# A change to a kernel

A Trainium2 kernel in raw Bass. Each change is traced through the code before it is run; then its result is given, and at the end why.

## The inputs

From the reference program:

~~~python
kernel_name = 'mk_cond_seq_d4_seqx_r4_8f9353'
~~~

The reference program's inputs, by name, type and shape:

~~~text
x: float32 [8, 512, 256]
cond_2048: float32 [8, 512]
itok_S_0_1023: int32 [512]
mask_BxSx1_fk1: float32 [8, 512, 1]
mask_BxS_ff1: float32 [8, 512]
L0_cond_ln_w: float32 [256]
L0_cond_ln_b: float32 [256]
L0_cond_Wq: float32 [256, 256]
L0_cond_bq: float32 [256]
L0_cond_Wk: float32 [256, 256]
L0_cond_bk: float32 [256]
L0_cond_Wv: float32 [256, 256]
L0_cond_bv: float32 [256]
L0_cond_W_emb: float32 [512, 512]
L0_cond_b_emb: float32 [512]
L0_cond_ln2_w: float32 [256]
L0_cond_ln2_b: float32 [256]
L0_cond_W_out: float32 [256, 256]
L0_cond_b_out: float32 [256]
L1_cond_ln_g: float32 [256]
L1_cond_ln_b: float32 [256]
L1_cond_ada_w: float32 [768, 512]
L1_cond_ada_b: float32 [768]
L1_cond_in_proj_w: float32 [1024, 256]
L1_cond_conv_w: float32 [512, 4]
L1_cond_conv_b: float32 [512]
L1_cond_x_proj_w: float32 [96, 512]
L1_cond_dt_proj_w: float32 [512, 64]
L1_cond_dt_proj_b: float32 [512]
L1_cond_A_log: float32 [512, 16]
L1_cond_D_param: float32 [512]
L1_cond_out_proj_w: float32 [256, 512]
L2_cond_norm_w: float32 [256]
L2_cond_norm_b: float32 [256]
L2_cond_q_w: float32 [256, 256]
L2_cond_q_b: float32 [256]
L2_cond_k_w: float32 [256, 256]
L2_cond_k_b: float32 [256]
L2_cond_v_w: float32 [256, 256]
L2_cond_v_b: float32 [256]
L2_cond_emb_w: float32 [512, 512]
L2_cond_emb_b: float32 [512]
L2_cond_sb_norm_w: float32 [256]
L2_cond_sb_norm_b: float32 [256]
L2_cond_out_w: float32 [256, 256]
L2_cond_out_b: float32 [256]
L3_cond_W_ada: float32 [512, 768]
L3_cond_b_ada: float32 [768]
L3_cond_gamma: float32 [256]
L3_cond_beta: float32 [256]
L3_cond_W_in: float32 [256, 1024]
L3_cond_conv_w: float32 [512, 1, 4]
L3_cond_conv_b: float32 [512]
L3_cond_W_xp: float32 [512, 96]
L3_cond_W_dt: float32 [64, 512]
L3_cond_b_dt: float32 [512]
L3_cond_A_log: float32 [512, 16]
L3_cond_D_param: float32 [512]
L3_cond_W_out: float32 [512, 256]
~~~

## The kernel

This version passes the check below. Parts that the changes do not touch are left out, as marked.

~~~python
from contextlib import ExitStack
import numpy as np
import concourse.bass as bass
from concourse import mybir
F32 = mybir.dt.float32
I32 = mybir.dt.int32
BF16 = mybir.dt.bfloat16
ALU = mybir.AluOpType
ACT = mybir.ActivationFunctionType
AX = mybir.AxisListType
P = 128
B, T, D = 8, 512, 256
TB = T // P
DH = D // P
# ... lines 15 to 20 left out
DI = 512
JB = DI // P
N = 16
R = 64
XD = R + 2 * N
TAPS = 4
# ... lines 27 to 40 left out
NVEC = _at
# ... lines 42 to 45 left out
def vec(tile, name):
    a, n = VEC_LAYOUT[name]
    return tile[:, a:a + n]
class Chain:
    def __init__(self, eng, sem, per, b):
        self.eng, self.sem, self.per, self.base, self.n = eng, sem, per, b * per, 0
# ... lines 52 to 69 left out
def linear_attention(nc, io, keep):
    with ExitStack() as ctx:
        sb = lambda name, shape: ctx.enter_context(nc.sbuf_tensor("l0_" + name, shape, F32))
        sems = Semaphores(nc, ctx)
        sem = lambda name: sems("l0_" + name)
        pb = lambda name: ctx.enter_context(nc.psum_tensor("l0_" + name, [P, 2, T], F32))
        vecs, ident, ones, eps, coef = (keep[k] for k in ("vecs", "ident", "ones", "eps", "coef"))
# ... lines 77 to 88 left out
        x_in = sb("x_in", [P, 2, TB, D])
        xn = sb("xn", [P, TB, D])
        xnT = sb("xnT", [P, DH, T])
        stats, moments, rstd = sb("stats", [P, TB, 6]), sb("moments", [P, TB, 2]), sb("rstd", [P, TB])
# ... lines 93 to 105 left out
        w_in, x_ld, heads_ok, stored = sem("w_in"), [sem("x_ld_even"), sem("x_ld_odd")], sem("heads_ok"), keep["x1_stored"]
        moments_ok, rstd_ok, xn_ok, xn_tr, xnT_ok = sem("moments"), sem("rstd"), sem("xn"), sem("xn_tr"), sem("xnT")
# ... lines 108 to 117 left out
        st_ok, qmax_ok, qsum_ok, qinv_ok, kinv_ok, st2_ok, ln_a, ln_b = (
            sem("st"), sem("qmax"), sem("qsum"), sem("qinv"), sem("kinv"), sem("st2"), sem("ln_a"), sem("ln_b"))
# ... lines 120 to 139 left out
        with nc.Block("layer0") as block:
# ... lines 141 to 327 left out
            def _(act):
# ... lines 329 to 335 left out
                def ln_rstd(b, mom, mom_ok, out, step, ok):
                    act.wait_ge(mom_ok, b + 1)
                    act.activation(out[:], mom[:, :, 1], ACT.Ln, bias=eps[:]).then_inc(step, 1)
                    act.wait_ge(step, b + 1)
                    act.activation(out[:], out[:], ACT.Exp, scale=-0.5).then_inc(ok, 1)
# ... lines 341 to 347 left out
                def body(b, p, has_prev, has_next):
# ... lines 349 to 351 left out
                    for h in range(DH):
                        last = act.activation(xnT[:, h, :], ps_t[:, h, :], ACT.Identity, scale=vec(vecs, "L0_ln_w")[:, h:h + 1],
                                              bias=vec(vecs, "L0_ln_b")[:, h:h + 1])
# ... lines 355 to 392 left out
            def _(pe):
# ... lines 394 to 409 left out
                def cond_turn(name):
                    for part in range(2 * DH):
                        first = part if name in ("L0", "L2") else (part + DH) % (2 * DH)
# ... lines 413 to 500 left out
UNITS = N * JB
DA_RING, DBU_RING, H_RING = 8, 3, 16
SUM_LAG = 9
EXP_LN = "natural_log_exp_and_others"
CREDIT = 8
# ... lines 506 to 512 stand in the diff
    if s >= DBU_RING:
        return DBU_RING
    return next(d for d in range(1, UNITS + 1) if d > s and dbu_slot(s - d + UNITS) == dbu_slot(s))
def h_slot(s):
    return s % H_RING
def mamba(nc, io, keep, layer, src, dst, gathered):
    pre = f"l{layer}_"
    L = f"L{layer}"
    li = STYLE.index(L)
    with ExitStack() as ctx:
        sb = lambda name, shape, dt=F32: ctx.enter_context(nc.sbuf_tensor(pre + name, shape, dt))
        sems = Semaphores(nc, ctx)
        sem = lambda name: sems(pre + name)
        vecs, ident, eps, coef = (keep[k] for k in ("vecs", "ident", "eps", "coef"))
        w_in, w_x, w_dt, w_out = sb("w_in", [P, DH, 2 * DI]), sb("w_x", [P, JB, XD]), sb("w_dt", [R, DI]), sb("w_out", [P, JB, D])
        gate = sb("gate", [P, 2, D])
        a_neg = sb("a_neg", [P, JB * N])
        x_in = sb("x_in", [P, TB, D])
        stats, moments, rstd = sb("stats", [P, TB, 6]), sb("moments", [P, TB, 2]), sb("rstd", [P, TB])
        modT = sb("modT", [P, DH, T])
        conv_in = sb("conv_in", [P, JB, T + TAPS - 1])
        work = sb("work", [P, JB, T])
        u = sb("u", [P, JB, T])
        z = sb("z", [P, 2, TB, DI])
        x_dbl = sb("x_dbl", [XD, 2, T])
        dt_in = conv_in[:, :, TAPS - 1:]
        dt = sb("dt", [P, 2, JB, T])
        duT = sb("duT", [P, 2, TB, DI])
        b_tok = sb("b_tok", [P, 2, TB, N])
# ... lines 542 to 548 stand in the diff
        res = sb("res", [P, TB, D])
        x_loads = TB if gathered else 1
        res_steps = OUT_PARTS
        idx = idx_x = y_rows = None
        if gathered:
# ... lines 554 to 556 left out
        ps_y = ctx.enter_context(nc.psum_tensor(pre + "ps_y", [P, JB, T], F32))
        ps_dbu = ctx.enter_context(nc.psum_tensor(pre + "ps_dbu", [P, DBU_RING, T], F32))
        misc = ctx.enter_context(nc.psum_tensor(pre + "misc", [P, T], F32))
        w_ld, a_exp_ok, pad_ok, x_ld, idx_ld, idx_ok = sem("w_ld"), sem("a_exp"), sem("pad"), sem("x_ld"), sem("idx_ld"), sem("idx_ok")
        mom_ok, rstd_ok, xn_ok, xn_tr, mod_ok = sem("mom"), sem("rstd"), sem("xn"), sem("xn_tr"), sem("mod")
        in_mm, xc_ok, conv_ok, z_ok, u_ok, xd_mm, xd_ok, b_tr, b_ok = (
            sem("in_mm"), sem("xc"), sem("conv"), sem("z"), sem("u"), sem("xd_mm"), sem("xd"), sem("b_tr"), sem("b"))
        dt_mm, dti_ok, ln_ok, dt_ok, du_ok, duT_tr, duT_ok = (
            sem("dt_mm"), sem("dti"), sem("ln"), sem("dt"), sem("du"), sem("duT_tr"), sem("duT"))
# ... lines 566 to 576 stand in the diff
        def first(b):
            return isinstance(b, int) and b == 0
        def early(b):
            return isinstance(b, int) and b < 2
        def bank(b, use, i=0):
            if not first(b):
                return misc[:]
            if use in ("x", "dt", "du"):
# ... lines 585 to 590 stand in the diff
            with eng.Fori(0, 2) as two:
                body(two * 2 + 1, 1, True, True, True)
                body(two * 2 + 2, 0, True, True, True)
            body(B - 3, (B - 3) % 2, True, True, True)
            body(B - 2, (B - 2) % 2, True, True, False)
            body(B - 1, (B - 1) % 2, True, False, False)
        passed_v, passed_p = sem("passed_v"), sem("passed_p")
        with nc.Block(f"layer{layer}") as block:
            @block.sync
            def _(sp):
# ... lines 601 to 603 left out
                def load_x(b):
                    if not gathered:
                        if not first(b):
                            sp.wait_ge(xn_tr, b * DH)
                        sp.dma_start(x_in[:], rows_of(src, b)).then_inc(x_ld, 16)
# ... lines 609 to 617 left out
                def gate_load(b, p):
                    if not early(b):
                        sp.wait_ge(og_ok, b * OUT_PARTS - OUT_PARTS)
                    sp.dma_start(gate[:, p, :], io["gates"][(0 if layer == 1 else 1), bass.ds(b, 1), :].to_broadcast([P, D])).then_inc(gate_ld, 16)
                def res_load(b):
                    sp.wait_ge(stored, b * 16 + 16)
                    sp.dma_start(res[:], rows_of(src, b)).then_inc(res_ld, 16)
                def out(b):
# ... lines 626 to 645 stand in the diff
                    gate_load(b, p)
                def y_store(b, p, tp):
                    sp.wait_ge(og_ok, b * OUT_PARTS + tp + 1)
                    sp.dma_start(y_dram[p][tp * 2 * P:(tp + 1) * 2 * P, :].rearrange("(k p) d -> p k d", p=P), og[:, tp, :, :]).then_inc(y_st, 16)
                sp.sem_inc(stored, 16)
                sp.sem_inc(y_st, 16)
                load_x(0)
                for tile, name in ((w_in, "w_in"), (w_x, "w_x"), (w_dt, "w_dt"), (w_out, "w_out")):
# ... lines 654 to 666 left out
            @block.scalar
            def _(act):
                act.preload_act_table_set(EXP_LN)
                act.activation(a_neg[:], vec(vecs, L + "_A_log"), ACT.Exp).then_inc(a_exp_ok, 1)
                act.wait_ge(a_ok, 1)
# ... lines 672 to 684 stand in the diff
                                   bias=coef[:, li, 1, half, bass.ds(b, 1)]).then_inc(mod_ok, 1)
                def x_part(b, j):
                    act.wait_ge(in_mm, b * JB + j + 1)
                    act.activation(conv_in[:, j, TAPS - 1:], bank(b, "x", j), ACT.Copy).then_inc(xc_ok, 1)
                def z_part(b, p, t):
                    act.wait_ge(z_mm, b * TB + t + 1)
# ... lines 691 to 697 stand in the diff
                        act.wait_ge(sum_ok, b * UNITS - UNITS + JB + H_RING)
                    act.activation(u[:], work[:], ACT.Silu).then_inc(u_ok, 1)
                def silu_z(b, p):
                    act.wait_ge(z_ok, b * TB + TB)
                    act.activation(z[:, p, :, :], z[:, p, :, :], ACT.Silu).then_inc(zs_ok, 1)
                def turned(b, j):
                    act.wait_ge(y_tr, b * JB + j + 1)
                    act.activation(y[:, j, :], misc[:], ACT.Copy).then_inc(yd_ok, 1)
                def xd(b, p):
                    act.wait_ge(xd_mm, b + 1)
# ... lines 708 to 717 stand in the diff
                def softplus_log(b, j):
                    act.wait_ge(dt_exp, b * JB + j + 1)
                    act.activation(work[:, j, :], work[:, j, :], ACT.Ln, bias=1.0).then_inc(ln_ok, 1)
                def du_tok(b, p, t):
# ... lines 722 to 745 stand in the diff
                        act.wait_ge(scan_ok, b * UNITS + s + 1 - DA_RING + CREDIT)
                        act.activation(dA[:, s % DA_RING, :], dt[:, p, j, :], ACT.Exp, scale=a_neg[:, j * N + n:j * N + n + 1]).then_inc(da_ok, 1)
                        if n + 1 < N:
                            if j == 0:
                                act.wait_ge(dbu_ok, b * UNITS + n * JB + CREDIT)
# ... lines 751 to 770 stand in the diff
            @block.vector
            def _(dve):
                dve.memset(conv_in[:, :, 0:TAPS - 1], 0.0).then_inc(pad_ok, 1)
                dve.sem_inc(scan_ok, CREDIT)
# ... lines 775 to 796 stand in the diff
                        dve.wait_ge(xc_ok, b * JB + j + 1)
                        if j == 0 and not first(b):
                            dve.wait_ge(dt_ok, b * JB)
# ... lines 800 to 811 stand in the diff
                def y_gate(b, p, j):
                    dve.wait_ge(sum_ok, b * UNITS + UNITS - JB + j + 1 + H_RING)
                    if j == 0:
                        dve.wait_ge(out_mm, b * OUT_PARTS + 1)
                        dve.wait_ge(zs_ok, b + 1)
                    dve.tensor_tensor(y[:, j, :].rearrange("p (t c) -> p t c", c=P), ps_y[:, j, :].rearrange("p (t c) -> p t c", c=P),
                                      z[:, p, :, j * P:(j + 1) * P], ALU.mult).then_inc(y_ok, 1)
                def out_gate(b, p, tp):
                    dve.wait_ge(out_mm, b * OUT_PARTS + tp + 2)
                    dve.wait_ge(res_ok, b * res_steps + CREDIT)
                    if tp == 0:
                        dve.wait_ge(gate_ld, b * 16 + 16)
# ... lines 824 to 837 stand in the diff
                            post_step(s, b - 1, 1 - p)
                        dve.wait_ge(da_ok, b * UNITS + s + 1)
                        dve.wait_ge(dbu_ok, b * UNITS + s + 1 + CREDIT)
                        dve.wait_ge(sum_ok, b * UNITS + s + 1)
# ... lines 842 to 850 stand in the diff
                for j in range(JB):
                    y_gate(B - 1, (B - 1) % 2, j)
                for s in range(UNITS):
                    post_step(s, B - 1, (B - 1) % 2)
            @block.gpsimd
            def _(pool):
# ... lines 857 to 860 left out
                def next_rows(b):
                    pool.wait_ge(xn_tr, b * DH)
                    pool.sem_inc(passed_p, 1)
                    pool.tensor_scalar(idx_x[:], idx_x[:], float(T), None, ALU.add).then_inc(idx_ok, 1)
                def gather_x(b, t):
                    if t == 0 and not first(b):
                        pool.wait_ge(idx_ok, b)
                        pool.sem_inc(passed_p, 1)
                    pool.indirect_dma_start(x_in[:, t, :], None, src[:, :], bass.IndirectOffsetOnAxis(ap=idx_x[:, t:t + 1], axis=0)).then_inc(x_ld, 16)
# ... lines 870 to 880 stand in the diff
                        pool.wait_ge(res_ld, b * 16 + 16)
                    pool.tensor_tensor(res[:, 2 * tp:2 * tp + 2, :], res[:, 2 * tp:2 * tp + 2, :], og[:, tp, :, :], ALU.add).then_inc(res_ok, 1)
                def gather_y(b, p, t):
                    if t == 0:
                        pool.wait_ge(y_st, b * OUT_PARTS * 16 + OUT_PARTS * 16 + 16)
                        pool.wait_ge(res_ok, b * OUT_PARTS + CREDIT)
                        pool.sem_inc(passed_p, 1)
                    pool.indirect_dma_start(y_rows[:, t, :], None, y_dram[p], bass.IndirectOffsetOnAxis(ap=idx[:, t:t + 1], axis=0)).then_inc(yr_ld, 16)
                def residual_rows(b, tp):
                    pool.wait_ge(yr_ld, (b * TB + TB) * 16)
                    if tp == 0:
                        pool.wait_ge(res_ld, b * 16 + 16)
                    pool.tensor_tensor(res[:, 2 * tp:2 * tp + 2, :], res[:, 2 * tp:2 * tp + 2, :], y_rows[:, 2 * tp:2 * tp + 2, :], ALU.add).then_inc(res_ok, 1)
# ... lines 894 to 924 stand in the diff
                        gather_y(B - 1, (B - 1) % 2, t)
                    for tp in range(OUT_PARTS):
                        residual_rows(B - 1, tp)
                else:
                    for tp in range(OUT_PARTS):
                        residual(B - 1, tp)
            @block.tensor
            def _(pe):
# ... lines 933 to 935 left out
                def xn_half(b, half):
                    pe.wait_ge(xn_ok, b + 1)
                    if first(b):
                        pass
                    elif half:
                        pe.wait_ge(mod_ok, b * DH + 1)
                    else:
                        pe.wait_ge(z_ok, b * TB)
# ... lines 944 to 987 stand in the diff
                        last = pe.matmul(bank(b, "xd")[0:XD, :], w_x[:, k, :], u[:, k, :], start=(k == 0), stop=(k == JB - 1), skip_group_check=True)
                    if half:
                        last.then_inc(xd_mm, 1)
                def b_turn(b, p):
                    pe.wait_ge(xd_ok, b + 1)
                    for t in range(TB):
                        last = pe.transpose(misc[:, t * XD:(t + 1) * XD], x_dbl[:, p, t * P:(t + 1) * P], ident[0:XD, 0:XD])
                    last.then_inc(b_tr, 1)
                def dt_proj(b, p, j):
                    if first(b):
                        pass
# ... lines 999 to 1016 stand in the diff
                def out_proj(b, t):
                    tp, i = t // 2, t % 2
                    if i:
# ... lines 1020 to 1058 stand in the diff
                        if s >= SUM_LAG:
                            sum_states(b, s - SUM_LAG)
                        elif has_post:
                            sum_states(b - 1, UNITS - SUM_LAG + s)
                        if j == 0:
                            pe.wait_ge(dub_ok, b * N + n + 1)
                        pe.wait_ge(scan_ok, b * UNITS + s + 1 - dbu_back(s) + CREDIT)
# ... lines 1066 to 1080 stand in the diff
                for j in range(JB):
                    y_turn(B - 1, j, False)
                for t in range(TB):
                    out_proj(B - 1, t)
        sems.clear(f"layer{layer}_clear")
# ... lines 1086 to 1098 left out
def softmax_attention(nc, io, keep):
    with ExitStack() as ctx:
        sb = lambda name, shape, dt=F32: ctx.enter_context(nc.sbuf_tensor("l2_" + name, shape, dt))
        sems = Semaphores(nc, ctx)
        sem = lambda name: sems("l2_" + name)
        vecs, ident, ones, eps, coef = (keep[k] for k in ("vecs", "ident", "ones", "eps", "coef"))
# ... lines 1105 to 1109 left out
        x_in = sb("x_in", [P, TB, D])
        xnT = sb("xnT", [P, DH, T])
        stats, moments, rstd = sb("stats", [P, TB, 6]), sb("moments", [P, TB, 2]), sb("rstd", [P, TB])
# ... lines 1113 to 1129 left out
        ps_y = ctx.enter_context(nc.psum_tensor("l2_ps_y", [P, T], F32))
# ... lines 1131 to 1133 left out
        w_ld, fill_ok, mask_ok, mask_p1, mask_p2, mask_p3, mask_st = (
            sem("w_ld"), sem("fill"), sem("mask"), sem("mask_p1"), sem("mask_p2"), sem("mask_p3"), sem("mask_st"))
        x_ld, mom_ok, rstd_ok, xn_ok, xn_tr, xnT_ok = sem("x_ld"), sem("mom"), sem("rstd"), sem("xn"), sem("xn_tr"), sem("xnT")
# ... lines 1137 to 1139 left out
        s_mm, smax_ok, m_tr, m1_ok, mr_ok, m2p_ok, m3_ok, exp_mm, exp_ok, pv_ok, yt_ok, y_tr, y_ok, inv_ok = (
# ... lines 1141 to 1145 left out
        st_ok, ln_a, ln_b, passed, passed_p = sem("st"), sem("ln_a"), sem("ln_b"), sem("passed"), sem("passed_p")
# ... lines 1147 to 1153 left out
        def first(b):
            return isinstance(b, int) and b == 0
# ... lines 1156 to 1167 left out
        with nc.Block("layer2") as block:
            @block.sync
            def _(sp):
                sp.sem_inc(stored, 16)
                def load_x(b):
                    if not first(b):
                        sp.wait_ge(xn_tr, b * DH)
                    sp.dma_start(x_in[:], rows_of(io["x2"], b)).then_inc(x_ld, 16)
# ... lines 1176 to 1286 left out
                def ln_stats(b, t2):
                    if t2 == 0:
                        dve.wait_ge(x_ld, b * 16 + 16)
                    for t in (2 * t2, 2 * t2 + 1):
                        last = dve.bn_stats(stats[:, t, :], x_in[:, t, :])
                    if t2:
                        last.then_inc(st_ok, 1)
                def ln_moments(b):
                    dve.wait_ge(st_ok, b + 1)
                    dve.sem_inc(passed, 1)
                    for t in range(TB):
                        last = dve.bn_aggr(moments[:, t, :], stats[:, t, :])
                    last.then_inc(mom_ok, 1)
                def ln_apply(b, t2):
                    if t2 == 0:
                        dve.wait_ge(rstd_ok, b + 1)
                    for t in (2 * t2, 2 * t2 + 1):
                        last = dve.tensor_scalar(x_in[:, t, :], x_in[:, t, :], moments[:, t, 0:1], rstd[:, t:t + 1], ALU.subtract, ALU.mult)
                    if t2:
                        last.then_inc(xn_ok, 1)
# ... lines 1307 to 1447 left out
                def ln_rstd(b, mom, mom_sem, out, step, ok):
                    act.wait_ge(mom_sem, b + 1)
                    act.activation(out[:], mom[:, :, 1], ACT.Ln, bias=eps[:]).then_inc(step, 1)
                    act.wait_ge(step, b + 1)
                    act.activation(out[:], out[:], ACT.Exp, scale=-0.5).then_inc(ok, 1)
# ... lines 1453 to 1533 left out
                def xn_half(b, h):
                    pe.wait_ge(xn_ok, b + 1)
                    take(halves[h], xnT_ok, b * DH + h + 1)
                    for t in range(TB):
                        last = pe.transpose(halves[h][:, t * P:(t + 1) * P], x_in[:, t, h * P:(h + 1) * P], ident[:])
                    last.then_inc(xn_tr, 1)
# ... lines 1540 to 1686 left out
def build(nc, io):
    with ExitStack() as ctx:
        sb = lambda name, shape: ctx.enter_context(nc.sbuf_tensor(name, shape, F32))
        keep = {
            "vecs": sb("vecs", [P, NVEC]),
            "ident": sb("ident", [P, P]),
# ... lines 1693 to 1695 left out
            "x1_stored": [ctx.enter_context(nc.semaphore(f"x1_stored_{p}")) for p in ("even", "odd")],
# ... lines 1697 to 1708 left out
    vecs = np.zeros((P, NVEC), np.float32)
# ... lines 1710 to 1775 left out
~~~

## The check

Each version is built for the chip and then run in the instruction-level simulator with its race detector on. The run must end, and the outputs must be finite and agree with the reference within bounds. A version can fail by a data race, a semaphore race, a deadlock, NaN or inf, wrong values, a read of memory that it has not written, or a refusal by the build. The simulator fills memory that was never written with NaN and refuses most reads of bytes that still belong to an earlier tile. The race detector takes semaphore waits and drains, with what follows from them, as order. Queue order serves between TensorE's matmuls and transposes, except in the row-tile case below; on another engine it does not order a compute instruction's write after an earlier compute instruction's read, whatever the distance. It also counts as data races, when nothing orders them, two engines on one PSUM bank and 32-partition quadrant, reads included; two matmuls from different row tiles of one tiling mode into one bank and quadrant; and two Pool instructions in which different Q7 cores both read or both write the same 16 partitions, the cores being counted from each operand's start partition. A wait on an engine's compute instruction covers its earlier compute instructions. Most reads of SBUF or PSUM bytes last written under another tensor's name are refused, padding included.

## Change 1, to the kernel above

~~~diff
--- before.py
+++ after.py
@@ -506,7 +506,7 @@
 C_GROUP = 4
 C_LOADS = N // C_GROUP
 OUT_PARTS = TB // 2
-PREP_V = 1 + JB * (TAPS - 1)
+PREP_V = JB * (TAPS - 1)
 def dbu_slot(s):
     return s % DBU_RING
 def dbu_back(s):
@@ -542,7 +542,8 @@
         c_all = sb("c_all", [P, 2, C_GROUP, T])
         dub = sb("dub", [P, 2, TB, DI])
         dA = sb("dA", [P, DA_RING, T])
-        shift = sb("shift", [P, TB])
+        shift, neg_rstd = sb("shift", [P, TB]), sb("neg_rstd", [P, TB])
+        diag_d = sb("diag_d", [P, JB, P])
         h = sb("h", [P, H_RING, T])
         y = sb("y", [P, JB, T])
         og = sb("og", [P, 2, 2, D])
@@ -566,11 +567,11 @@
         c_st, c_ld = sem("c_st"), [sem("c_ld0"), sem("c_ld1")]
         dub_ok, da_ok, dbu_ok, scan_ok, hc_ok, sum_ok = (
             sem("dub"), sem("da"), sem("dbu"), sem("scan"), sem("hc"), sem("sum"))
-        z_mm, zs_ok, skip_ok, y_tr, yd_ok = sem("z_mm"), sem("zs"), sem("skip"), sem("y_tr"), sem("yd")
+        z_mm, zs_ok, y_tr, yd_ok = sem("z_mm"), sem("zs"), sem("y_tr"), sem("yd")
         y_ok, out_mm, og_ok, res_ld, res_ok, stored, y_st, yr_ld = (
             sem("y"), sem("out_mm"), sem("og"), sem("res_ld"), sem("res"), sem("stored"), sem("y_st"), sem("yr_ld"))
-        gate_ld, prep_v, ln_step, dt_exp, a_ok, shift_ok = (
-            sem("gate_ld"), sem("prep_v"), sem("ln_step"), sem("dt_exp"), sem("a_ok"), sem("shift"))
+        gate_ld, prep_v, ln_step, dt_exp, a_ok, dtr_ok, shift_ok, diag_ok, st_ok = (
+            sem("gate_ld"), sem("prep_v"), sem("ln_step"), sem("dt_exp"), sem("a_ok"), sem("dtr"), sem("shift"), sem("diag_d"), sem("st"))
         def rows_of(ap, b):
             return ap[bass.ds(b * T, T), :].rearrange("(k p) d -> p k d", p=P)
         y_dram = (io["y_even"], io["y_odd"])
@@ -585,6 +586,8 @@
                 return ps_y[:, i, :]
             if use == "xn":
                 return ps_dbu[:, i, :]
+            if use == "z":
+                return (ps_dbu[:, 2, :], misc[:], ps_dbu[:, 0, :], ps_dbu[:, 1, :])[i]
             return ps_dbu[:, 2, :] if use == "xd" else misc[:]
         def batches(eng, body):
             body(0, 0, False, True, True)
@@ -626,20 +629,21 @@
                     sp.wait_ge(res_ok, b * res_steps + res_steps + CREDIT)
                     sp.dma_start(rows_of(dst, b), res[:]).then_inc(stored, 16)
                 def body(b, p, has_post, has_prep, has_far):
+                    if has_far:
+                        load_x(b + 2)
                     if has_post:
                         res_load(b - 1)
                     c_load(b, p, 2)
-                    if has_far:
-                        load_x(b + 2)
                     c_load(b, p, 3)
                     if has_prep:
                         c_out(b + 1, 1 - p)
+                    if has_post and gathered:
+                        for tp in range(OUT_PARTS):
+                            y_store(b - 1, 1 - p, tp)
+                    if has_prep:
                         sp.wait_ge(c_st, b * 16 + 32)
                         c_load(b + 1, 1 - p, 0)
                     if has_post:
-                        if gathered:
-                            for tp in range(OUT_PARTS):
-                                y_store(b - 1, 1 - p, tp)
                         out(b - 1)
                     if has_prep:
                         c_load(b + 1, 1 - p, 1)
@@ -672,13 +676,17 @@
                 def ln_rstd(b):
                     act.wait_ge(mom_ok, b + 1)
                     act.activation(rstd[:], moments[:, :, 1], ACT.Ln, bias=eps[:]).then_inc(ln_step, 1)
-                    act.wait_ge(ln_step, b + 1)
-                    act.activation(rstd[:], rstd[:], ACT.Exp, scale=-0.5).then_inc(rstd_ok, 1)
-                def ln_apply(b):
-                    act.wait_ge(shift_ok, b + 1)
-                    for t in range(TB):
+                    act.wait_ge(ln_step, b * 2 + 1)
+                    act.activation(rstd[:], rstd[:], ACT.Exp, scale=-0.5).then_inc(ln_step, 1)
+                    act.wait_ge(ln_step, b * 2 + 2)
+                    act.activation(neg_rstd[:], rstd[:], ACT.Copy, scale=-1.0).then_inc(rstd_ok, 1)
+                def ln_apply(b, part):
+                    if part == 0:
+                        act.wait_ge(shift_ok, b + 1)
+                    for t in (2 * part, 2 * part + 1):
                         last = act.activation(x_in[:, t, :], x_in[:, t, :], ACT.Identity, scale=rstd[:, t:t + 1], bias=shift[:, t:t + 1])
-                    last.then_inc(xn_ok, 1)
+                    if part:
+                        last.then_inc(xn_ok, 1)
                 def mod(b, half):
                     act.wait_ge(xn_tr, b * DH + half + 1)
                     act.activation(modT[:, half, :], bank(b, "xn", half), ACT.Identity, scale=coef[:, li, 0, half, bass.ds(b, 1)],
@@ -691,7 +699,7 @@
                     if t == 0:
                         if not early(b):
                             act.wait_ge(y_ok, b * JB - JB)
-                    act.activation(z[:, p, t, :], misc[:], ACT.Copy).then_inc(z_ok, 1)
+                    act.activation(z[:, p, t, :], bank(b, "z", t), ACT.Copy).then_inc(z_ok, 1)
                 def silu_u(b):
                     act.wait_ge(conv_ok, b * JB + JB)
                     if not first(b):
@@ -708,10 +716,9 @@
                     if not early(b):
                         act.wait_ge(c_st, b * 16 - 16)
                     act.activation(x_dbl[:, p, :], bank(b, "xd")[0:XD, :], ACT.Copy).then_inc(xd_ok, 1)
-                def dt_raw(b, j):
-                    act.wait_ge(dt_mm, b * JB + j + 1)
-                    act.activation(dt_in[:, j, :], bank(b, "dt", j), ACT.Identity, bias=vec(vecs, L + "_dt_b")[:, j:j + 1])
-                    act.activation(work[:, j, :], bank(b, "dt", j), ACT.Abs, bias=vec(vecs, L + "_dt_b")[:, j:j + 1]).then_inc(dti_ok, 1)
+                def softplus_abs(b, j):
+                    act.wait_ge(dtr_ok, b * JB + j + 1)
+                    act.activation(work[:, j, :], dt_in[:, j, :], ACT.Abs).then_inc(dti_ok, 1)
                 def softplus_exp(b, j):
                     act.wait_ge(dti_ok, b * JB + j + 1)
                     act.activation(work[:, j, :], work[:, j, :], ACT.Exp, scale=-1.0).then_inc(dt_exp, 1)
@@ -722,24 +729,31 @@
                     act.wait_ge(duT_tr, b * TB + t + 1)
                     act.activation(duT[:, p, t, :], bank(b, "du", t), ACT.Copy).then_inc(duT_ok, 1)
                 def prep_step(s, b, p):
-                    if s == 3: ln_rstd(b)
-                    if s == 6: ln_apply(b)
-                    if s in (10, 12): mod(b, (s - 10) // 2)
-                    if s in (14, 18, 22, 26): x_part(b, (s - 14) // 4)
-                    if s == 36: xd(b, p)
-                    if s in (40, 42, 44, 46): dt_raw(b, (s - 40) // 2)
+                    if s in (3, 6, 9, 12): x_part(b, (s - 3) // 3)
+                    if s == 33: xd(b, p)
+                    if s in (40, 42, 44, 46): softplus_abs(b, (s - 40) // 2)
                     if s in (41, 43, 45, 47): softplus_exp(b, (s - 41) // 2)
                     if s in (42, 44, 46, 48): softplus_log(b, (s - 42) // 2)
+                    if first(b):
+                        if s in (13, 14, 15, 16): z_part(b, p, s - 13)
+                    elif s in (45, 47, 49, 51): z_part(b, p, (s - 45) // 2)
                     if s in (57, 59, 61, 63): du_tok(b, p, (s - 57) // 2)
+                def far_step(s, b):
+                    if s == 31: ln_rstd(b)
+                    if s in (36, 37): ln_apply(b, s - 36)
+                    if s in (53, 55): mod(b, (s - 53) // 2)
                 def scale_rows(p, n, t):
                     return act.activation(dub[:, n % 2, t, :], duT[:, p, t, :], ACT.Copy, scale=b_tok[:, p, t, n:n + 1])
+                def first_rows(b, p, t):
+                    act.wait_ge(duT_ok, b * TB + t + 1)
+                    if t == 0:
+                        act.wait_ge(b_ok, b + 1)
+                        if not first(b):
+                            act.wait_ge(dbu_ok, b * UNITS - JB + CREDIT)
+                    last = scale_rows(p, 0, t)
+                    if t == TB - 1:
+                        last.then_inc(dub_ok, 1)
                 def body(b, p, has_post, has_prep, has_far):
-                    act.wait_ge(duT_ok, b * TB + TB)
-                    act.wait_ge(b_ok, b + 1)
-                    act.wait_ge(dbu_ok, b * UNITS - JB + CREDIT)
-                    for t in range(TB):
-                        last = scale_rows(p, 0, t)
-                    last.then_inc(dub_ok, 1)
                     act.wait_ge(dt_ok, b * JB + JB)
                     for s in range(UNITS):
                         n, j = s // JB, s % JB
@@ -751,20 +765,31 @@
                             last = scale_rows(p, n + 1, j)
                             if j == TB - 1:
                                 last.then_inc(dub_ok, 1)
-                        if s in (1, 3, 5, 7): z_part(b, p, s // 2)
-                        if has_post and s in (16, 20, 24, 28): turned(b - 1, (s - 16) // 4)
-                        if s == 32:
+                        if has_post and s in (14, 16, 18, 20): turned(b - 1, (s - 14) // 2)
+                        if s == 28:
                             if has_prep:
                                 silu_u(b + 1)
                             silu_z(b, p)
                             act.preload_act_table_set(EXP_LN)
+                        if has_far: far_step(s, b + 2)
                         if has_prep:
                             prep_step(s, b + 1, 1 - p)
-                for s in range(UNITS):
-                    if s == 32:
-                        silu_u(0)
-                        act.preload_act_table_set(EXP_LN)
-                    prep_step(s, 0, 0)
+                            if n + 1 == N: first_rows(b + 1, 1 - p, j)
+                def opening():
+                    ln_rstd(0)
+                    for part in range(2):
+                        ln_apply(0, part)
+                    for half in range(DH):
+                        mod(0, half)
+                    for s in range(UNITS):
+                        if s == 28:
+                            silu_u(0)
+                            act.preload_act_table_set(EXP_LN)
+                        far_step(s, 1)
+                        prep_step(s, 0, 0)
+                    for t in range(TB):
+                        first_rows(0, 0, t)
+                opening()
                 batches(act, body)
                 for j in range(JB):
                     turned(B - 1, j)
@@ -775,22 +800,22 @@
                 dve.wait_ge(pad_ok, 1)
                 dve.wait_ge(a_exp_ok, 1)
                 dve.tensor_scalar(a_neg[:], a_neg[:], -1.0, None, ALU.mult).then_inc(a_ok, 1)
-                def ln_stats_half(b):
-                    dve.wait_ge(x_ld, (b + 1) * 16 * x_loads)
-                    for t in range(TB // 2):
-                        dve.bn_stats(stats[:, t, :], x_in[:, t, :])
-                def ln_stats(b):
-                    for t in range(TB // 2, TB):
+                for j in range(JB):
+                    last = dve.tensor_scalar(diag_d[:, j, :], ident[:], vec(vecs, L + "_D")[:, j:j + 1], None, ALU.mult)
+                last.then_inc(diag_ok, 1)
+                def ln_stats(b, part):
+                    if part == 0:
+                        dve.wait_ge(x_ld, (b + 1) * 16 * x_loads)
+                    for t in (2 * part, 2 * part + 1):
                         last = dve.bn_stats(stats[:, t, :], x_in[:, t, :])
-                    last.then_inc(prep_v, 1)
-                    dve.wait_ge(prep_v, b * PREP_V + 1)
+                    if part:
+                        last.then_inc(st_ok, 1)
+                def ln_moments(b):
+                    dve.wait_ge(st_ok, b + 1)
                     dve.sem_inc(passed_v, 1)
                     for t in range(TB):
                         last = dve.bn_aggr(moments[:, t, :], stats[:, t, :])
                     last.then_inc(mom_ok, 1)
-                def ln_shift(b):
-                    dve.wait_ge(rstd_ok, b + 1)
-                    dve.scalar_tensor_tensor(shift[:], moments[:, :, 0], -1.0, rstd[:], ALU.mult, ALU.mult).then_inc(shift_ok, 1)
                 def tap(b, j, k):
                     wcol = VEC_LAYOUT[L + "_conv_w"][0] + j * TAPS
                     if k == 0:
@@ -800,12 +825,15 @@
                         dve.tensor_scalar(work[:, j, :], conv_in[:, j, 0:T], vecs[:, wcol:wcol + 1],
                                           vec(vecs, L + "_conv_b")[:, j:j + 1], ALU.mult, ALU.add).then_inc(prep_v, 1)
                     else:
-                        dve.wait_ge(prep_v, b * PREP_V + 1 + j * (TAPS - 1) + k)
+                        dve.wait_ge(prep_v, b * PREP_V + j * (TAPS - 1) + k)
                         dve.scalar_tensor_tensor(work[:, j, :], conv_in[:, j, k:k + T], vecs[:, wcol + k:wcol + k + 1], work[:, j, :],
                                                  ALU.mult, ALU.add).then_inc(prep_v if k < TAPS - 1 else conv_ok, 1)
                 def b_copy(b, p):
                     dve.wait_ge(b_tr, b + 1)
                     dve.tensor_copy(b_tok[:, p, :, :], misc[:, 0:TB * XD].rearrange("p (t c) -> p t c", c=XD)[:, :, R:R + N]).then_inc(b_ok, 1)
+                def dt_raw(b, j):
+                    dve.wait_ge(dt_mm, b * JB + j + 1)
+                    dve.tensor_scalar(dt_in[:, j, :], bank(b, "dt", j), vec(vecs, L + "_dt_b")[:, j:j + 1], None, ALU.add).then_inc(dtr_ok, 1)
                 def softplus_sum(b, p, j):
                     dve.wait_ge(ln_ok, b * JB + j + 1)
                     dve.scalar_tensor_tensor(dt[:, p, j, :], dt_in[:, j, :], 0.0, work[:, j, :], ALU.max, ALU.add).then_inc(dt_ok, 1)
@@ -824,14 +852,15 @@
                     dve.tensor_tensor(og[:, tp, :, :], misc[:].rearrange("p (k d) -> p k d", d=D),
                                       gate[:, p:p + 1, :].to_broadcast([P, 2, D]), ALU.mult).then_inc(og_ok, 1)
                 def prep_step(s, b, p):
-                    if s == 0: ln_stats_half(b)
-                    if s == 1: ln_stats(b)
-                    if s == 4: ln_shift(b)
-                    if 15 <= s < 15 + JB * TAPS: tap(b, (s - 15) // TAPS, (s - 15) % TAPS)
-                    if s == 37: b_copy(b, p)
-                    if s in (44, 46, 48, 50): softplus_sum(b, p, (s - 44) // 2)
+                    if 9 <= s < 9 + JB * TAPS: tap(b, (s - 9) // TAPS, (s - 9) % TAPS)
+                    if s == 34: b_copy(b, p)
+                    if s in (36, 38, 40, 42): dt_raw(b, (s - 36) // 2)
+                    if s in (43, 45, 47, 49): softplus_sum(b, p, (s - 43) // 2)
+                def far_step(s, b):
+                    if s in (25, 26): ln_stats(b, s - 25)
+                    if s == 27: ln_moments(b)
                 def post_step(s, b, p):
-                    if s in (49, 52): out_gate(b, p, (s - 49) // 3)
+                    if s in (24, 28): out_gate(b, p, (s - 24) // 4)
                 def body(b, p, has_post, has_prep, has_far):
                     for s in range(UNITS):
                         if has_post:
@@ -842,9 +871,15 @@
                         dve.tensor_tensor_scan(h[:, h_slot(s), :], dA[:, s % DA_RING, :], ps_dbu[:, dbu_slot(s), :],
                                                0.0, ALU.mult, ALU.add).then_inc(scan_ok, 1)
                         if has_post and s in (5, 6, 7, 8): y_gate(b - 1, 1 - p, s - 5)
+                        if has_far:
+                            far_step(s, b + 2)
                         if has_prep:
                             prep_step(s, b + 1, 1 - p)
+                for part in range(2):
+                    ln_stats(0, part)
+                ln_moments(0)
                 for s in range(UNITS):
+                    far_step(s, 1)
                     prep_step(s, 0, 0)
                 dve.wait_ge(w_ld, 16 * 4)
                 batches(dve, body)
@@ -870,11 +905,9 @@
                 def dt_u(b, p, j):
                     pool.wait_ge(dt_ok, b * JB + j + 1)
                     pool.tensor_tensor(dt_in[:, j, :], dt[:, p, j, :], u[:, j, :], ALU.mult).then_inc(du_ok, 1)
-                def skip_term(b, j):
-                    pool.wait_ge(xd_mm, b + 1)
-                    pool.wait_ge(du_ok, b * JB + j + 1)
-                    pool.sem_inc(passed_p, 1)
-                    pool.tensor_scalar(u[:, j, :], u[:, j, :], vec(vecs, L + "_D")[:, j:j + 1], None, ALU.mult).then_inc(skip_ok, 1)
+                def ln_shift(b):
+                    pool.wait_ge(rstd_ok, b + 1)
+                    pool.tensor_tensor(shift[:], moments[:, :, 0], neg_rstd[:], ALU.mult).then_inc(shift_ok, 1)
                 def residual(b, tp):
                     pool.wait_ge(og_ok, b * OUT_PARTS + tp + 1)
                     if tp == 0:
@@ -894,31 +927,32 @@
                 def body(b, p, has_post, has_prep, has_far):
                     for s in range(UNITS):
                         if gathered and has_far:
-                            if s == 16: next_rows(b + 2)
-                            if s in (18, 20, 22, 24): gather_x(b + 2, (s - 18) // 2)
+                            if s == 4: next_rows(b + 2)
+                            if s in (6, 8, 10, 12): gather_x(b + 2, (s - 6) // 2)
                         if gathered and has_post:
-                            if s in (56, 57, 58, 59): gather_y(b - 1, 1 - p, s - 56)
-                            if s in (62, 63): residual_rows(b - 1, s - 62)
+                            if s in (40, 41, 42, 43): gather_y(b - 1, 1 - p, s - 40)
+                            if s in (53, 58): residual_rows(b - 1, (s - 53) // 5)
                         if has_post:
-                            if not gathered and s in (51, 54): residual(b - 1, (s - 51) // 3)
+                            if not gathered and s in (34, 37): residual(b - 1, (s - 34) // 3)
+                        if has_far and s == 32: ln_shift(b + 2)
                         n, j = s // JB, s % JB
                         if s % (C_GROUP * JB) == 0:
                             g = n // C_GROUP
                             pool.wait_ge(c_ld[g % 2], b * 32 + (g // 2) * 16 + 16)
                         pool.wait_ge(scan_ok, b * UNITS + s + 1 + CREDIT)
                         pool.tensor_tensor(h[:, h_slot(s), :], h[:, h_slot(s), :], c_all[:, (n // C_GROUP) % 2, n % C_GROUP, :], ALU.mult).then_inc(hc_ok, 1)
-                        if has_prep and s in (44, 46, 48, 50): dt_u(b + 1, 1 - p, (s - 44) // 2)
-                        if has_prep and s in (52, 53, 54, 55): skip_term(b + 1, s - 52)
+                        if has_prep and s in (43, 45, 47, 49): dt_u(b + 1, 1 - p, (s - 43) // 2)
                 if gathered:
                     for t in range(TB):
                         gather_x(0, t)
+                ln_shift(0)
+                if gathered:
                     next_rows(1)
                     for t in range(TB):
                         gather_x(1, t)
+                ln_shift(1)
                 for j in range(JB):
                     dt_u(0, 0, j)
-                for j in range(JB):
-                    skip_term(0, j)
                 batches(pool, body)
                 if gathered:
                     for t in range(TB):
@@ -944,44 +978,44 @@
                     for t in range(TB):
                         last = pe.transpose(bank(b, "xn", half)[:, t * P:(t + 1) * P], x_in[:, t, half * P:(half + 1) * P], ident[:])
                     last.then_inc(xn_tr, 1)
-                def in_proj(b, e, after_post):
+                def in_proj(b, e):
                     if e == 0:
                         pe.wait_ge(mod_ok, b * DH + DH)
-                    elif first(b):
-                        pass
-                    elif after_post:
-                        pe.wait_ge(yd_ok, (b - 2) * JB + e)
-                    else:
+                    elif not first(b):
                         pe.wait_ge(xc_ok, b * JB + e)
                     for k in range(DH):
                         last = pe.matmul(bank(b, "x", e), w_in[:, k, e * P:(e + 1) * P], modT[:, k, :], start=(k == 0), stop=(k == DH - 1))
                     last.then_inc(in_mm, 1)
                 def z_proj(b, t):
-                    if t == 0:
-                        pe.wait_ge(duT_ok, b * TB + TB)
+                    if first(b):
+                        pass
+                    elif t == 0:
+                        pe.wait_ge(dtr_ok, b * JB + JB)
                     else:
                         pe.wait_ge(z_ok, b * TB + t)
                     for k in range(DH):
-                        last = pe.matmul(misc[:], modT[:, k, t * P:(t + 1) * P], w_in[:, k, DI:2 * DI], start=(k == 0), stop=(k == DH - 1))
+                        last = pe.matmul(bank(b, "z", t), modT[:, k, t * P:(t + 1) * P], w_in[:, k, DI:2 * DI], start=(k == 0), stop=(k == DH - 1))
                     last.then_inc(z_mm, 1)
                 def y_turn(b, j, x_too):
                     pe.wait_ge(y_ok, b * JB + j + 1)
-                    if x_too:
-                        pe.wait_ge(xc_ok, (b + 2) * JB + j + 1)
-                    elif j:
+                    if j:
                         pe.wait_ge(yd_ok, b * JB + j)
+                    elif x_too:
+                        pe.wait_ge(xc_ok, (b + 2) * JB + JB)
                     elif isinstance(b, int) and b == B - 1:
                         pe.wait_ge(og_ok, b * OUT_PARTS)
                     else:
-                        pe.wait_ge(z_ok, b * TB + 2 * TB)
+                        pe.wait_ge(duT_ok, (b + 1) * TB + TB)
                     for t in range(TB):
                         last = pe.transpose(misc[:, t * P:(t + 1) * P], y[:, j, t * P:(t + 1) * P], ident[:])
                     last.then_inc(y_tr, 1)
                 def x_proj(b, half, after_post):
                     if half == 0:
                         pe.wait_ge(u_ok, b + 1)
+                        if first(b):
+                            pe.wait_ge(z_ok, 1)
                         if after_post:
-                            pe.wait_ge(yd_ok, b * JB - JB)
+                            pe.wait_ge(og_ok, b * OUT_PARTS - OUT_PARTS)
                         else:
                             pe.wait_ge(xc_ok, b * JB + JB)
                     for k in (2 * half, 2 * half + 1):
@@ -999,18 +1033,18 @@
                     elif j == 0:
                         pe.wait_ge(b_ok, b + 1)
                     else:
-                        pe.wait_ge(dti_ok, b * JB + j)
+                        pe.wait_ge(dtr_ok, b * JB + j)
                     pe.matmul(bank(b, "dt", j), w_dt[:, j * P:(j + 1) * P], x_dbl[0:R, p, :], start=True, stop=True).then_inc(dt_mm, 1)
-                def du_turn(b, t, after_post):
+                def du_turn(b, t, before_far):
                     pe.wait_ge(du_ok, b * JB + JB)
                     if first(b):
                         pass
                     elif t:
                         pe.wait_ge(duT_ok, b * TB + t)
-                    elif after_post:
-                        pe.wait_ge(og_ok, b * OUT_PARTS - OUT_PARTS)
+                    elif before_far:
+                        pe.wait_ge(mod_ok, (b + 1) * DH + DH)
                     else:
-                        pe.wait_ge(dti_ok, b * JB + JB)
+                        pe.wait_ge(z_ok, b * TB + TB)
                     for j in range(JB):
                         last = pe.transpose(bank(b, "du", t)[:, j * P:(j + 1) * P], dt_in[:, j, t * P:(t + 1) * P], ident[:])
                     last.then_inc(duT_tr, 1)
@@ -1020,39 +1054,41 @@
                         pass
                     elif tp:
                         pe.wait_ge(og_ok, b * OUT_PARTS + tp)
-                    elif isinstance(b, int) and b >= B - 2:
-                        pe.wait_ge(yd_ok, b * JB + JB)
                     else:
                         pe.wait_ge(yd_ok, b * JB + JB)
-                        pe.wait_ge(dti_ok, b * JB + 3 * JB)
                     for k in range(JB):
                         last = pe.matmul(misc[:, i * D:(i + 1) * D], y[:, k, t * P:(t + 1) * P], w_out[:, k, :], start=(k == 0), stop=(k == JB - 1),
                                          skip_group_check=True)
                     if i:
                         last.then_inc(out_mm, 1)
-                def prep_step(s, b, p, after_post):
-                    if first(b) and s == 10:
-                        pe.wait_ge(w_ld, 16 * 4)
-                    if s in (9, 11): xn_half(b, (s - 9) // 2)
-                    if s in (12, 16, 20, 24): in_proj(b, (s - 12) // 4, after_post)
-                    if s in (34, 35): x_proj(b, s - 34, after_post)
-                    if s == 37: b_turn(b, p)
-                    if s in (39, 41, 43, 45): dt_proj(b, p, (s - 39) // 2)
-                    if s in (56, 58, 60, 62): du_turn(b, (s - 56) // 2, after_post)
-                def add_turned(j, src, start, stop):
-                    for t in range(TB):
-                        last = pe.matmul(ps_y[:, j, t * P:(t + 1) * P], src[:, t * P:(t + 1) * P], ident[:], is_transpose=True,
-                                         start=(start and t == 0), stop=stop, skip_group_check=True)
-                    return last
+                def prep_step(s, b, p, after_post, before_far):
+                    if s in (1, 4, 7, 10): in_proj(b, (s - 1) // 3)
+                    if first(b):
+                        if s in (11, 12, 13, 14): z_proj(b, s - 11)
+                    elif s in (44, 46, 48, 50): z_proj(b, (s - 44) // 2)
+                    if s in (30, 31): x_proj(b, s - 30, after_post)
+                    if s == 34: b_turn(b, p)
+                    if s in (36, 38, 40, 42): dt_proj(b, p, (s - 36) // 2)
+                    if s in (56, 58, 60, 62): du_turn(b, (s - 56) // 2, before_far)
+                def far_step(s, b):
+                    if s in (52, 54): xn_half(b, (s - 52) // 2)
+                def skip_term(b, j):
+                    if not first(b):
+                        pe.wait_ge(y_ok, b * JB - JB + j + 1)
+                    elif j == 0:
+                        pe.wait_ge(diag_ok, 1)
+                    for t in range(TB):
+                        pe.matmul(ps_y[:, j, t * P:(t + 1) * P], u[:, j, t * P:(t + 1) * P], diag_d[:, j, :], start=(t == 0), stop=False,
+                                  skip_group_check=True)
                 def sum_states(b, s):
                     n, j = s // JB, s % JB
                     if n == 0:
-                        if not first(b):
-                            pe.wait_ge(y_ok, b * JB - JB + j + 1)
-                        pe.wait_ge(skip_ok, b * JB + j + 1)
-                        add_turned(j, u[:, j, :], True, False)
+                        skip_term(b, j)
                     pe.wait_ge(hc_ok, b * UNITS + s + 1 + CREDIT)
-                    add_turned(j, h[:, h_slot(s), :], False, n == N - 1).then_inc(sum_ok, 1)
+                    for t in range(TB):
+                        last = pe.matmul(ps_y[:, j, t * P:(t + 1) * P], h[:, h_slot(s), t * P:(t + 1) * P], ident[:], is_transpose=True,
+                                         start=False, stop=(n == N - 1), skip_group_check=True)
+                    last.then_inc(sum_ok, 1)
                 def body(b, p, has_post, has_prep, has_far):
                     for s in range(UNITS):
                         n, j = s // JB, s % JB
@@ -1066,15 +1102,20 @@
                         for t in range(TB):
                             last = pe.transpose(ps_dbu[:, dbu_slot(s), t * P:(t + 1) * P], dub[:, n % 2, t, j * P:(j + 1) * P], ident[:])
                         last.then_inc(dbu_ok, 1)
-                        if s in (0, 2, 4, 6): z_proj(b, s // 2)
-                        if has_post and s in (14, 18, 22, 26):
-                            y_turn(b - 1, (s - 14) // 4, has_prep)
-                        if has_post and s in (47, 48, 50, 51):
-                            out_proj(b - 1, (47, 48, 50, 51).index(s))
+                        if has_post and s in (13, 15, 17, 19):
+                            y_turn(b - 1, (s - 13) // 2, has_prep)
+                        if has_post and s in (21, 22, 25, 26):
+                            out_proj(b - 1, (21, 22, 25, 26).index(s))
+                        if has_far:
+                            far_step(s, b + 2)
                         if has_prep:
-                            prep_step(s, b + 1, 1 - p, has_post)
+                            prep_step(s, b + 1, 1 - p, has_post, has_far)
+                for half in range(DH):
+                    xn_half(0, half)
+                pe.wait_ge(w_ld, 16 * 4)
                 for s in range(UNITS):
-                    prep_step(s, 0, 0, False)
+                    far_step(s, 1)
+                    prep_step(s, 0, 0, False, True)
                 batches(pe, body)
                 for s in range(UNITS - SUM_LAG, UNITS):
                     sum_states(B - 1, s)
~~~

### Trace

1. Hunks in order, without judgement.
- PREP_V drops from 13 to 12 (counts on `prep_v`).
- SBUF gains `neg_rstd` [P,4] and `diag_d` [P,4,128].
- `skip_ok` goes; `dtr_ok`, `diag_ok` and `st_ok` come.
- `bank` gains a "z" use for batch 0: ps_dbu[2], misc, ps_dbu[0], ps_dbu[1].
- SP: `load_x(b + 2)` moves first, `y_store` moves before the `c_st` wait.
- ACT: `ln_rstd` has three steps and `ln_apply` two parts. `softplus_abs` replaces `dt_raw`, `far_step` is new, `first_rows` moves to the end of the previous body, and `opening` is new.
- DVE: builds `diag_d`, has `ln_stats`/`ln_moments` with `st_ok`, takes over `dt_raw`, and gets a new schedule.
- Pool: `ln_shift` arrives, `skip_term` leaves, slots move.
- PE: waits on misc are rewritten, `skip_term` becomes a matmul with `diag_d`, and `xn_half` moves to `far_step`.

2. PREP_V. Taps k=0,1,2 increment `prep_v`, k=3 increments `conv_ok`, so there are 3 per j and 12 per batch. Tap (b,j,k) waits for b*12+3j+k. For b=0, j=1, k=1 that is 4: three from j=0 and one from j=1. Batch 1, j=0, k=1 waits for 13. The counts agree.

3. Space. Summing the printed tensors of a gathered layer gives about 209.4 KB: h 32768; z, dt, duT, c_all, dub and dA 16384 each; conv_in 8240; w_in, work, u and y 8192 each; the rest smaller; `y_rows` taken as 4096; the new 2064 included. About 212,800 bytes are usable, so about 3.4 KB remain for `keep`. `ident` takes 512; NVEC, `coef` and `ones` are left out. No overflow can be shown from printed lines, though it is a real risk.

4. LayerNorm chain. `ln_step` gets two increments per batch: waits for b*2+1 and b*2+2 are exact (1,2 then 3,4). Is `rstd` overwritten while `ln_apply(b-1)` still reads it? `ln_apply(b-1)` gives `xn_ok`, then `xn_tr`, then the reload, then `x_ld`, `st_ok` and `mom_ok`, on which ACT waits. `moments` and `neg_rstd` are covered by the same path, since the Pool read of `ln_shift(b-1)` precedes `shift_ok`. The Pool operands are all SBUF, so they are legal. shift = mean * (-rstd) is the same value as before.

5. Skip term. `pe.matmul(ps_y[...], u[...], diag_d[:, j, :], start=(t == 0)...)` computes u.T @ diag(D), tokens on partitions, the same layout as the transposed h. start at t=0 clears the bank's bits; t=1..3 overwrite where bits are clear, as the Trainium skill's PSUM page states for has_written; the h transposes then add. `diag_ok` is waited for before the first use at PE s=9 of body 0. Reuse of the ps_y bank waits for `y_ok` of that j. Rewriting u in `silu_u(b+1)` waits for `sum_ok` b*64+4+16, which covers units 0..3 and thus all four skip terms.

6. SP order, middle body. `load_x(b+2)` waits for `xn_tr` (b+2)*2, reached at PE s=54 of body b-1. `c_load` 3 frees near s=32, `c_out(b+1)` needs ACT s=33, then `y_store` serves the Pool's `gather_y` at s=40. `c_load(b+1,0)` needs group 2 to be consumed, about s=48. No cycle is visible. The opening's place of `load_x(1)` is left out (lines 654 to 666).

7. misc in a steady body, uses for batch b+1: `x_proj` waits for og_ok; `b_turn` for xd_ok; `dt_proj` j=0 for b_ok, then dtr_ok; `z_proj` t=0 for dtr_ok, then z_ok; `xn_half(b+2,0)` for z_ok (b+2)*4; half 1 for mod_ok; `du_turn` for mod_ok (b+2)*2. The post part: `y_turn` j=0 waits for xc_ok, `out_proj` for yd_ok. Each use waits for the reader just before it, so this chain closes.

8. misc in the opening, where batch 0 uses other banks. `in_proj(0,e)` goes to ps_y[e]. `z_proj(0,t)` at s=11..14 goes to ps_dbu[2], misc, ps_dbu[0], ps_dbu[1], after mod_ok 2 freed banks 0 and 1. `x_proj(0)` at s=30 goes to ps_dbu[2] and waits for z_ok 1. `b_turn(0)` at s=34 writes misc after xd_ok 1, which ACT signals after all four z_parts, so that write is ordered.
DVE then reads it: `dve.wait_ge(b_tr, b + 1)` and `dve.tensor_copy(b_tok..., misc[:, 0:TB * XD]...)`, signalled by b_ok = 1. Who waits for b_ok before misc is written again?

9. The next misc writer is `far_step(52, 1)`, i.e. `xn_half(1, 0)`. `first(1)` is false, so `bank` returns misc. Its waits are `xn_ok` 2 and, by `else: pe.wait_ge(z_ok, b * TB)`, z_ok 4. Each is followed back:
- z_ok 4 comes from `z_part(0,..,3)` at ACT s=16, before `b_turn(0)` was issued.
- xn_ok 2 comes from `ln_apply(1,1)` at ACT s=37. Before it ACT waited for shift_ok 2, mom_ok 2, xd_mm 1, conv_ok and z_mm. shift_ok 2 comes from Pool after rstd_ok 2, which comes from ACT. mom_ok 2 comes from DVE s=27, and `b_copy(0)` is at DVE s=34, later in the queue.
- PE's own waits from s=34 to s=51: `dt_proj(0, j)` takes `if first(b): pass`, so neither b_ok nor dtr_ok is waited for; `z_proj(0)` has already run; `du_turn(0)`, which waits for du_ok, comes only at s=56.
No wait reached by PE at s=52 follows `b_copy(0)`.

10. So the transposes of `xn_half(1, 0)` write misc columns 0..511 while DVE's read of columns 0..383 is unordered: different engines, same bank, all quadrants. The PSUM page asks for a semaphore guard by bank and quadrant. Before the change `xn_half(1)` ran in body 0, after `du_turn(0)` had waited for du_ok and thus for DVE work past b_copy, which closed this hole. Moving it into the opening removes that cover.

11. Remaining places. `first_rows(0,0,t)` skips the dbu_ok wait only for b=0, when dub is fresh; for b+1 it waits for dbu_ok (b+1)*64-4+CREDIT, the last reads of slot 0 at n=14. `work` in `softplus_abs(0)` follows dtr_ok, which leads back through PE to u_ok and `silu_u`'s read. DVE's `dt_raw` reads PSUM with one tensor input, which is legal.

12. Weighing. The misc conflict in the opening of the first mamba layer lies on every schedule, since the detector goes by waits and none leads from `b_copy(0)` to `xn_half(1, 0)`. The space total and the unseen place of `load_x(1)` are only possibilities. The forecast is a data race on PSUM bank misc.

Verdict before the run: it fails with a data race (chance of passing: 6 in 100).

### Result

The version failed with a data race.

~~~text
PsumBankConflict: PSUM bank conflict (core 0): PE WRITE(l1_misc) and the earlier DVE READ(l1_misc) both use PSUM bank 7, partitions 0-31, and nothing orders them: the earlier instruction is DVE instruction #368 and engine PE is only synchronized with DVE instructions through #367.
Prior Instruction I-3744 : DVE TensorCopy wait:S[l1_b_tr]>=1 out=[dt.float32@l1_b_tok_set:[[128, 128], [1, 64]]] in=[dt.float32@l1_misc_set+64:[[512, 128], [96, 4], [1, 16]]]  update:S[l1_b]++1
Current Instruction I-7400 :  PE Matmult wait:S[l1_z]>=4 out=[dt.float32@l1_misc_set:[[512, 128], [1, 128]]] in=[dt.float32@ident_set:[[128, 128], [1, 128]], dt.float32@l1_x_in_set:[[1024, 128], [1, 128]]] start_tensor_calc=True stop_tensor_calc=True is_transpose=True tile_size=(128, 128) tile_position=(0, 0) 
~~~

## Trying a fix

Steps 8 to 10 found it: the DVE read I-3744 of `l1_misc` is `b_copy(0)`, which raises `l1_b`; the PE write I-7400, waiting for `l1_z`>=4, is `xn_half(1, 0)`. DVE #368 lies beyond PE's knowledge through #367. The repair makes this writer wait for `b_ok`.

~~~diff
--- before.py
+++ after.py
@@ -975,4 +975,5 @@
                         pe.wait_ge(mod_ok, b * DH + 1)
                     else:
+                        pe.wait_ge(b_ok, b)
                         pe.wait_ge(z_ok, b * TB)
                     for t in range(TB):
~~~

For b = 1 the count is 1, given by `b_copy(0)` at DVE s=34 after PE's `b_turn(0)` at s=34, so PE at s=52 neither races nor blocks. Later batches meet the count already through `dt_proj`, and the next increment follows a later `b_turn`. No space is added. Printed bank reuse in the opening and in the bodies otherwise closes; left-out lines and a fault hidden behind this one remain the risk. Chance of passing: 85 in 100.

The patched version passed the check.

The pass confirms the missing edge: PE waits for `b_copy(0)` before it rewrites `misc`, so the patch cures the fault; the patched version was not run on a chip. Half 1 needs no wait of its own, since it follows half 0 in PE's queue. The change stays whole; only an overlap of `xn_half(1, 0)` with that read is given up. No other place to mend shows.

## Why change 1 failed

The rule is the PSUM page's: two engines' accesses to one bank and quadrant need a semaphore between them, whatever the columns. A wait on an older reader of `misc` does not cover a later one on another engine. Before the change, `du_ok` supplied the order, since it stood behind DVE's softplus sums.

A chip would be exposed too: an overlap raises `PSUM_COLLISION`, and an early transpose could replace bytes `b_copy` still needs. Whether the two overlap in time on a chip was not measured.

The trace in hindsight. The forecast was right, and steps 8 to 10 decided it. Step 7 gives one wrong count: in body b, `du_turn(b + 1, ...)` waits for `mod_ok` (b+3)*2, by `pe.wait_ge(mod_ok, (b + 1) * DH + DH)` with b+1 as its batch, not (b+2)*2; the larger count is the one that covers both `mod` reads of batch b+2. Step 10 overstates the read: `b_copy` takes only 16 columns in each 96, from column 64 on, all within 0..383; the conflict is by bank and stands. Step 7 leaves out `in_proj` e=0, which waits only for `mod_ok`; PE is ordered after `du_tok` through the `dub_ok` wait at s=0, since `first_rows` waits for `duT_ok`. Step 3 rested on an assumed `y_rows` and unseen `keep` tensors, and step 6 on the unseen place of `load_x(1)`. The patched version passes, which settles the space doubt and finds no deadlock there. No second fault was asserted.

To carry over. When a writer of a shared PSUM bank moves earlier into a prologue whose first batch skips waits, trace from each last reader of that bank to the new writer, because a wait on an older use of the bank does not cover a later reader on another engine.
